# A change to a kernel

A Trainium2 kernel in raw Bass. Each change is traced through the code before it is run; then its result is given, and at the end why.

## The inputs

From the reference program:

~~~python
kernel_name = 'mk_xattn_ffn_d2_seqx_r8_4cc5ed'
~~~

The reference program's inputs, by name, type and shape:

~~~text
x: float32 [32, 128, 128]
ctx_1024: float32 [32, 128, 128]
mask_BxSxS2_ik1: int32 [32, 128, 128]
L0_xattn_Wq: float32 [128, 128]
L0_xattn_Wk: float32 [128, 128]
L0_xattn_Wv: float32 [128, 128]
L0_xattn_Wo: float32 [128, 128]
L0_ffn_W1: float32 [512, 128]
L0_ffn_b1: float32 [512]
L0_ffn_W2: float32 [128, 512]
L0_ffn_b2: float32 [128]
L1_xattn_Wq: float32 [128, 128]
L1_xattn_bq: float32 [128]
L1_xattn_Wk: float32 [32, 128]
L1_xattn_bk: float32 [32]
L1_xattn_Wv: float32 [32, 128]
L1_xattn_bv: float32 [32]
L1_xattn_Wo: float32 [128, 128]
L1_xattn_bo: float32 [128]
L1_xattn_ln_g: float32 [128]
L1_xattn_ln_b: float32 [128]
L1_ffn_wg_red: float32 [16, 128]
L1_ffn_wg: float32 [8, 16]
L1_ffn_w1: float32 [8, 128, 512]
L1_ffn_b1: float32 [8, 512]
L1_ffn_w2: float32 [8, 512, 128]
L1_ffn_b2: float32 [8, 128]
~~~

## The kernel

This version passes the check below. Parts that the changes do not touch are left out, as marked.

~~~python
from contextlib import ExitStack
import numpy as np
import concourse.bass as bass
from concourse import mybir
ALU = mybir.AluOpType
ACT = mybir.ActivationFunctionType
AX = mybir.AxisListType
F32 = mybir.dt.float32
BF16 = mybir.dt.bfloat16
F16 = mybir.dt.float16
I32 = mybir.dt.int32
B, S, D = 32, 128, 128
HEADS, DK = 16, 8
# ... lines 14 to 16 left out
EXPERTS, GATE = 8, 16
QUARTERS = 4
HQ = HEADS // QUARTERS
PAIR = 2 * S
PAIRS = B // 2
BODY = 6
# ... lines 23 to 25 left out
NB = (B - AHEAD) // BODY
QSLOT = (0, 0, 1, 0, 1, 2)
KSLOT = (0, 1, 0, 2, 1, 0)
SLOTS = len(QSLOT)
# ... lines 30 to 36 stand in the diff
RW = 2 * D + 4
SCORE_AT, TOKEN_AT = 2 * D, 2 * D + 1
TOKENS = B * S
# ... lines 40 to 44 left out
def build(nc, a, out):
    ctx = ExitStack()
    with ctx:
        def sb(name, shape, dt=F32):
            return ctx.enter_context(nc.sbuf_tensor(name, shape, dt))
        sems = {}
        def sem(name):
            if name not in sems:
                sems[name] = ctx.enter_context(nc.semaphore(name))
            return sems[name]
        def count(value):
            return max(value, 0) if isinstance(value, int) else value
        bank = [ctx.enter_context(nc.psum_tensor(f"bank{i}", [128, 512], F32)) for i in range(8)]
        SCORE = bank[0:2]
        SCORET = bank[2:4]
        PVOUT = bank[4]
        MAXT = bank[7][:, 256:320].bitcast(BF16)
# ... lines 62 to 67 stand in the diff
        eyeb = sb("eyeb", [128, 128], BF16)
        ones = sb("ones", [128, 128])
        warm = sb("warm", [128, 1])
# ... lines 71 to 93 left out
        mask = sb("mask", [128, BODY, 128], BF16)
# ... lines 95 to 102 left out
        rotB = [sb(f"rotB{i}", [128, PAIR]) for i in range(2)]
        full = [sb(f"full{i}", [128, PAIR]) for i in range(2)]
        rest = [sb(f"rest{i}", [128, PAIR]) for i in range(2)]
# ... lines 106 to 122 stand in the diff
        omv = sb("omv", [128, 2])
        orstd = sb("orstd", [128, 1])
        oln = sb("oln", [128, 128])
# ... lines 126 to 175 left out
        before = sb("before", [128, 128], BF16)
        onesb = sb("onesb", [128, 128], BF16)
        rows_d = nc.dram_tensor("expert_rows", [(EXPERTS + 1) * REGION, RW], F32, kind="Internal").ap()
        xd = a["x"].rearrange("b s d -> s b d")
        maskd = a["mask"].rearrange("b q k -> q b k")
# ... lines 181 to 186 stand in the diff
            (F1[:], a["F1"]), (F2[:], a["F2"].rearrange("(c p) n -> p c n", p=128)), (wgr[:], a["wg"]),
            (eyeb[:], a["eyeb"]), (negI[:], a["negI"]), (upper[:], a["upper"]),
# ... lines 189 to 228 left out
        def is_batch(t):
            return not isinstance(t, int) or 0 <= t < B
        def is_pair(p):
            return not isinstance(p, int) or 0 <= p < PAIRS
        def pair(k):
            return body["i"] * (BODY // 2) + k // 2
# ... lines 235 to 251 left out
        def _(sp):
# ... lines 253 to 258 left out
            def attention(L):
                T0, P0 = L * B, L * PAIRS
                n_kv = (HEADS, KV1)[L]
# ... lines 262 to 294 left out
                        sp.wait_ge(sem("negmaxT_ready"), t + T0 + 1)
# ... lines 296 to 356 left out
        def _(pe):
            pe.wait_ge(sem("first_loaded"), FIRST_LOADED)
            def quantize_sums():
                for i in range(2):
                    pe.wait_ge(sem("abs_summed"), count(i + 1))
                    nc.tensor.matmul(bank[i][:, 0:1], ones[:], qred[:, i:i + 1], start=True, stop=True).then_inc(sem("abs_total"), 1)
                pe.wait_ge(sem("gate_unit"), count(5))
                nc.tensor.transpose(bank[2][0:GATE, 0:EXPERTS], wgs[:, 1, :], eye[0:EXPERTS, 0:EXPERTS]).then_inc(sem("gate_T"), 1)
                pe.wait_ge(sem("quantized"), 2)
                pe.wait_ge(sem("gate_unitT"), 1)
            def attention(L):
# ... lines 368 to 380 stand in the diff
                def project_q(k, half):
                    p = pair(k)
                    if is_pair(p) and half <= 1 - L:
                        if half == 0:
                            pe.wait_ge(sem("xnT_ready"), p + P0 + 1)
                            if L == 0:
                                pe.wait_ge(sem("k_rotated"), count(2 * p))
                            else:
                                pe.wait_ge(sem("k_full"), p + P0)
                        mm = nc.tensor.matmul(QK[:, half * PAIR:(half + 1) * PAIR], W0[:, 1, :] if half else WQ, xnT[:],
                                              start=True, stop=True)
                        if half == 1 - L:
                            mm.then_inc(sem("q_projected"), 1)
                def project_k(k, half):
                    p, b = pair(k), turn(k)
                    if is_pair(p) and half <= 1 - L:
                        if half == 0:
# ... lines 398 to 400 left out
                            else:
                                pe.wait_ge(sem("q_full"), p + P0 + 1)
                        mm = nc.tensor.matmul(QK[0:m, half * PAIR:(half + 1) * PAIR], W0[:, 3, :] if half else WK, ctxT[b][:],
                                              start=True, stop=True)
                        if half == 1 - L:
                            mm.then_inc(sem("k_projected"), 1)
# ... lines 407 to 413 stand in the diff
                            o = VAL[:, h * 128:h * 128 + m]
                            mm = nc.tensor.matmul(o, ctxT[b][:, h * S:(h + 1) * S], WV, start=True, stop=(L == 0))
                            if L:
                                mm = nc.tensor.matmul(o, ones[0:1, :], rowsb[0:1, 0, 0:m], start=False, stop=True)
                        mm.then_inc(sem("v_projected"), 1)
                def scores(t, c, k):
                    if not is_batch(t):
                        return
                    pb, tb = turn(k), k % 2
                    if c == 0:
                        pe.wait_ge(sem(f"q_stacked{L}{pb}"), 16 * SLOTS * turns(k))
                        pe.wait_ge(sem(f"k_stacked{L}{pb}"), 16 * SLOTS * turns(k))
                        if L:
                            pe.wait_ge(sem("mask_made"), pair(k) + 1)
                    pe.wait_ge(sem("maxima"), count(4 * (t + T0) + c - 1))
                    o = SCORE[c % 2]
                    if L:
                        nc.tensor.matmul(o[:].rearrange("p (h k) -> p h k", h=HQ), negI[:],
                                         mask[:, k % BODY, :].unsqueeze(1).broadcast_to([128, HQ, 128]),
                                         start=True, stop=False, skip_group_check=True)
                    for i in range(HQ):
                        h = c * HQ + i
                        kv = h if L == 0 else c
                        mm = nc.tensor.matmul(o[:, i * 128:(i + 1) * 128], Qs[pb][0:TERMS, h, tb * S:(tb + 1) * S],
                                              Ks[pb][0:TERMS, kv, tb * S:(tb + 1) * S],
                                              start=(L == 0), stop=True, skip_group_check=bool(L))
                    mm.then_inc(sem("scores_ready"), 1)
                def scoresT(t, c, k):
                    if not is_batch(t):
                        return
# ... lines 444 to 450 stand in the diff
                                         negI[:].unsqueeze(1).broadcast_to([128, HQ, 128]),
                                         start=True, stop=False, skip_group_check=True)
                        mm = nc.tensor.matmul(o[:].rearrange("p (h q) -> p h q", h=HQ), Ks[pb][0:ROWS, c, tb * S:(tb + 1) * S],
                                              Qs[pb][0:ROWS, c * HQ:(c + 1) * HQ, tb * S:(tb + 1) * S],
                                              start=False, stop=True, skip_group_check=True)
                    else:
                        for i in range(HQ):
                            h = c * HQ + i
                            mm = nc.tensor.matmul(o[:, i * 128:(i + 1) * 128], Ks[pb][0:ROWS, h, tb * S:(tb + 1) * S],
                                                  Qs[pb][0:ROWS, h, tb * S:(tb + 1) * S], start=True, stop=True)
                    mm.then_inc(sem("scoresT_ready"), 1)
                def pv(t, c, k):
# ... lines 463 to 482 stand in the diff
                        pe.wait_ge(sem("negmax_split"), 4 * (t + T0) + 4)
                        pe.wait_ge(sem("negmaxT_ready"), count(t + T0))
                        nc.tensor.transpose(MAXT, negp[:].rearrange("p c h -> p (c h)"),
                                            eyeb[:]).then_inc(sem("negmax_transposed"), 1)
                def out_transpose(t):
                    if is_batch(t):
# ... lines 489 to 492 left out
                        pe.wait_ge(sem("outT_ready"), count(t + T0))
                        nc.tensor.transpose(OUTT, (onorm if L == 0 else oln)[:], eye[:]).then_inc(sem("out_transposed"), 1)
                def out_project(t):
                    if is_batch(t):
                        if is_batch(t + 3):
                            pe.wait_ge(sem("negmaxT_ready"), t + T0 + 4)
                        pe.wait_ge(sem("outT_ready"), t + T0 + 1)
                        mm = nc.tensor.matmul(OUTP, oT[:], WO, start=True, stop=(L == 0))
                        if L:
                            mm = nc.tensor.matmul(OUTP, ones[0:1, :], rowsb[0:1, 1, :], start=False, stop=True)
                        mm.then_inc(sem("out_projected"), 1)
                def project(j, half):
                    if j % 2 == 0:
                        project_q(j + 6, half)
                    else:
# ... lines 508 to 525 stand in the diff
                        project_v(j + 4)
# ... lines 527 to 533 stand in the diff
                    if is_pair(p):
                        pe.wait_ge(sem("f_xn_ready"), 2 * p + 2)
                        pe.wait_ge(sem("f_xnT_ready"), count(p - 1))
                        for h in range(2):
                            mm = nc.tensor.transpose(bank[b][:, h * S:(h + 1) * S], fxn[:, b, h, :], eye[:])
                        mm.then_inc(sem("f_transposed"), 1)
                def up(p, b):
                    if is_pair(p):
                        pe.wait_ge(sem("f_xnT_ready"), p + 1)
                        for c in range(FC):
                            if c % 2 == 0:
                                pe.wait_ge(sem("f_relu"), count(FC * (p - 1) + c + 2))
                            mm = nc.tensor.matmul(bank[2 + c // 2][:, c % 2 * PAIR:(c % 2 + 1) * PAIR], F1[:, c * 128:(c + 1) * 128],
                                                  fxnT[:, b, :], start=True, stop=True)
                            if c % 2 == 1:
                                mm.then_inc(sem("f_up"), 1)
                def down(p, b):
                    pe.wait_ge(sem("f_relu"), FC * (p + 1))
                    for h in range(2):
                        pe.wait_ge(sem("f_added"), count(2 * p + h - 1))
                        for c in range(FC):
                            mm = nc.tensor.matmul(bank[(4, 7)[h]][:, 0:128], hT[:, b, c, h * S:(h + 1) * S], F2[:, c, :],
                                                  start=(c == 0), stop=(c == FC - 1))
                        mm.then_inc(sem("f_down"), 1)
# ... lines 558 to 568 left out
            def gate():
                G = B // 4
                def transposes(g):
# ... lines 572 to 574 left out
                    for h in range(4):
                        mm = nc.tensor.transpose(bank[g % 2][:, h * S:(h + 1) * S], XR[:, 4 * g + h, 0:D], eye[:])
# ... lines 577 to 582 left out
                def logits(g):
                    pe.wait_ge(sem("m_reduced_read"), g + 1)
                    pe.wait_ge(sem("logits_centred"), count(g - 1))
                    for h in range(4):
                        mm = nc.tensor.matmul(bank[4 + g % 2][:, h * EXPERTS:(h + 1) * EXPERTS],
                                              xrT[g % 2][:, h * S:(h + 1) * S], wgT[:], start=True, stop=True)
                    mm.then_inc(sem("m_logits"), 1)
                def ranks(g):
# ... lines 591 to 594 left out
                    mm = nc.tensor.matmul(o, before[:], ch.rearrange("p t e -> p (t e)"), start=True, stop=False, skip_group_check=True)
                    for i in range(3):
                        mm = nc.tensor.matmul(o[:, (i + 1) * EXPERTS:].rearrange("p (t e) -> p t e", e=EXPERTS), onesb[:],
                                              ch[:, i:i + 1, :].broadcast_to([128, 3 - i, EXPERTS]),
                                              start=False, stop=(g == 0 and i == 2), skip_group_check=True)
                    if g:
                        pe.wait_ge(sem("summed"), g)
                        mm = nc.tensor.matmul(o.rearrange("p (t e) -> p t e", e=EXPERTS), onesb[:],
# ... lines 603 to 617 left out
            def experts():
                def step(j, r, turn):
# ... lines 620 to 624 left out
                    if not isinstance(j, int) or 0 <= j + 1 < BLOCKS:
# ... lines 626 to 628 left out
                        for c in range(FC):
                            mm = nc.tensor.matmul(bank[1 + n1][:, c * 128:(c + 1) * 128], W1e[n1][:, c * 128:(c + 1) * 128], bxT[n1],
                                                  start=True, stop=True)
                        mm.then_inc(sem("b_up"), 1)
                    if not isinstance(j, int) or 0 <= j < BLOCKS:
# ... lines 634 to 638 left out
                        for c in range(FC):
                            mm = nc.tensor.matmul(bank[4 + r][:, 0:D], bhT[r][:, c * 128:(c + 1) * 128],
# ... lines 641 to 657 left out
        def _(act):
            act.wait_ge(sem("ones_set"), 1)
            nc.scalar.activation(warm[:], ones[:, 0:1], ACT.Exp).then_inc(sem("warm"), 1)
            def attention(L):
                T0, P0 = L * B, L * PAIRS
                def evac_xnT(k):
                    p = pair(k)
                    if is_pair(p):
                        act.wait_ge(sem("xn_transposed"), p + P0 + 1)
                        act.wait_ge(sem("q_projected"), count(p + P0))
                        nc.scalar.copy(xnT[:], XNT).then_inc(sem("xnT_ready"), 1)
                def whole(k, which):
                    p = pair(k)
                    if is_pair(p):
                        m = (128, KV1 * DK)[which]
                        nm = "qk"[which]
                        act.wait_ge(sem(f"{nm}_projected"), p + P0 + 1)
                        act.wait_ge(sem(f"{nm}_pieces"), count(3 * (p + P0)))
                        nc.scalar.activation(full[which][0:m, :], QK[0:m, 0:PAIR], ACT.Identity, bias=cols[0:m, which:which + 1]
                                             ).then_inc(sem(f"{nm}_full"), 1)
                def high(k, which):
                    p = pair(k)
                    if is_pair(p):
                        m = 128 if L == 0 or which == 0 else KV1 * DK
                        nm = "qk"[which]
                        act.wait_ge(sem(f"{nm}_full"), p + P0 + 1)
                        act.wait_ge(sem(f"{nm}_stacked{L}{turn(k - 2)}"), count(16 * SLOTS * turns(k - 2)))
                        nc.scalar.copy(piece[which][0:m, 0, :], full[which][0:m, :]).then_inc(sem(f"{nm}_high"), 1)
                def values(k):
                    p = pair(k)
                    if is_pair(p):
                        n_kv = (HEADS, KV1)[L]
# ... lines 690 to 706 stand in the diff
                        if is_batch(t - 3):
                            act.wait_ge(sem("out_transposed"), (t + T0) - 2)
                        act.wait_ge(sem(f"max_rows{L}{k % 2}"), count(16 * pair(k)))
                        nc.scalar.copy(negpT[k % 2][:], MAXT[0:3 * HEADS, :]).then_inc(sem("negmaxT_ready"), 1)
                def evac_out(t):
                    if is_batch(t):
                        act.wait_ge(sem("out_transposed"), t + T0 + 1)
                        act.wait_ge(sem("out_projected"), count(t + T0))
                        if L == 0:
                            nc.scalar.copy(oT[:], OUTT).then_inc(sem("outT_ready"), 1)
                        else:
                            nc.scalar.activation(oT[:], OUTT, ACT.Identity, bias=cols[:, 3:4], scale=cols[:, 2:3]
                                                 ).then_inc(sem("outT_ready"), 1)
                def normalise(k):
                    p = pair(k)
                    if is_pair(p):
                        act.wait_ge(sem("shifted"), 2 * (p + P0) + 2)
                        act.wait_ge(sem("xn_transposed"), count(p + P0))
                        for i in range(2):
                            x = X[:, 2 * p + i, :] if isinstance(p, int) else X[:, bass.ds(p * 2 + i, 1), :].rearrange("p o d -> p (o d)")
                            nc.scalar.activation(xn[:, i, :], x, ACT.Identity, bias=shift[:, i:i + 1], scale=rstd[:, i:i + 1]
# ... lines 728 to 733 stand in the diff
                        high(j + 5, 0)
                        normalise(j + 7)
# ... lines 736 to 750 left out
            def ffn(early):
                def evac_xnT(p, b):
                    if is_pair(p):
                        act.wait_ge(sem("f_transposed"), p + 1)
                        act.wait_ge(sem("f_up"), count(2 * (p - 1)))
                        nc.scalar.copy(fxnT[:, b, :], bank[b][:, 0:PAIR]).then_inc(sem("f_xnT_ready"), 1)
# ... lines 757 to 819 left out
        def _(pool):
# ... lines 821 to 829 left out
            def rstd_of(name, index, n, mv_, rs_, depth=1):
                pool.wait_ge(sem(name + "_stats"), count(2 * n * (index + 1)))
                pool.wait_ge(sem(name), count(n * (index + 1 - depth)))
                nc.gpsimd.tensor_tensor(rs_, mv_[:, :, 1:2].rearrange("p n o -> p (n o)"), powers[:, 5:5 + n], ALU.add).then_inc(sem(name + "_rstd"), 1)
                pool.wait_ge(sem(name + "_rstd"), 2 * index + 1)
                nc.gpsimd.tensor_tensor(rs_, rs_, powers[:, 0:n], ALU.pow).then_inc(sem(name + "_rstd"), 1)
            def attention(L):
                T0, P0 = L * B, L * PAIRS
                def whole(k, which):
                    p = pair(k)
                    if is_pair(p):
                        nm = "qk"[which]
                        pool.wait_ge(sem(f"{nm}_rotated"), 2 * p + 2)
                        pool.wait_ge(sem(f"{nm}_pieces"), count(3 * (p + P0)))
                        nc.gpsimd.tensor_tensor(full[which][:], rotA[which][:], rotB[which][:], ALU.add).then_inc(sem(f"{nm}_full"), 1)
                def cut(k, which):
                    p = pair(k)
                    if is_pair(p):
                        nm = "qk"[which]
                        m = 128 if L == 0 or which == 0 else KV1 * DK
                        h, f, r, pc = (piece[which][0:m, 0, :], full[which][0:m, :], rest[which][0:m, :], piece[which])
                        pool.wait_ge(sem(f"{nm}_high"), p + P0 + 1)
                        nc.gpsimd.tensor_tensor(pc[0:m, 1, :], f, h, ALU.subtract).then_inc(sem(f"{nm}_pieces"), 1)
# ... lines 853 to 863 stand in the diff
                        pool.wait_ge(sem("out_centred"), count(t))
                        nc.gpsimd.tensor_tensor(orstd[:], omv[:, 1:2], powers[:, 5:6], ALU.add).then_inc(sem("out_rstd"), 1)
                        pool.wait_ge(sem("out_rstd"), 2 * t + 1)
                        nc.gpsimd.tensor_tensor(orstd[:], orstd[:], powers[:, 0:1], ALU.pow).then_inc(sem("out_rstd"), 1)
                def shift_of(p):
                    pool.wait_ge(sem("xn_ready_rstd"), 2 * (p + P0) + 2)
                    nc.gpsimd.tensor_tensor(shift[:], mv[:, :, 0], rstd[:], ALU.mult).then_inc(sem("shifted"), 1)
                    pool.wait_ge(sem("shifted"), 2 * (p + P0) + 1)
                    nc.gpsimd.tensor_tensor(shift[:], zero[:, 0:2], shift[:], ALU.subtract).then_inc(sem("shifted"), 1)
                def step(t, j):
                    k, which = (j + 4, 1) if j % 2 == 0 else (j + 5, 0)
                    if L == 0:
# ... lines 876 to 888 stand in the diff
            for i in range(3):
                nc.gpsimd.memset(Qs[i][0:TERMS], 0.0).then_inc(sem("stacks_cleared"), 1)
# ... lines 891 to 896 left out
            def ffn_rstd(p, b):
                if is_pair(p):
                    rstd_of("f_xn_ready", p, 2, fmv[:, b], frstd[:, b], 2)
            def ffn_bias(p):
                if is_pair(p):
                    pool.wait_ge(sem("f_xn_ready"), 2 * p + 2)
                    x = X[:, 2 * p:2 * p + 2, :] if isinstance(p, int) else X[:, bass.ds(p * 2, 2), :]
                    nc.gpsimd.tensor_tensor(x, x, rowsb[:, 2:3, :].broadcast_to([128, 2, 128]), ALU.add).then_inc(sem("f_biased"), 1)
# ... lines 905 to 916 left out
            nc.gpsimd.tensor_tensor(mrstd[:], mmv[:, :, 1], powers[:, 5:6].broadcast_to([128, B]), ALU.add).then_inc(sem("m_rstd"), 1)
# ... lines 918 to 942 left out
        def _(dve):
            nc.vector.memset(ones[:], 1.0).then_inc(sem("ones_set"), 1)
            nc.vector.memset(XR[:, :, SCORE_AT:RW], 0.0).then_inc(sem("tails_cleared"), 1)
# ... lines 946 to 953 stand in the diff
            def norm_stats(name, index, n, src, st_, mv_):
                for i in range(n):
                    nc.vector.bn_stats(st_[:, i, :], src(i)).then_inc(sem(name + "_stats"), 1)
# ... lines 957 to 960 left out
            def norm_apply(name, index, n, src, mv_, rs_, dst):
                dve.wait_ge(sem(name + "_rstd"), count(2 * (index + 1)))
                for i in range(n):
                    nc.vector.tensor_scalar(dst(i), src(i), mv_[:, i, 0:1], rs_[:, i:i + 1], ALU.subtract, ALU.mult
                                            ).then_inc(sem(name), 1)
            def attention(L):
                T0, P0 = L * B, L * PAIRS
                n_kv = (HEADS, KV1)[L]
                NORM = (2, 4)[L]
# ... lines 970 to 973 left out
                def x_stats(k):
                    p = pair(k)
                    if is_pair(p):
                        dve.wait_ge(sem("xn_ready"), count(2 * (p + P0)))
                        norm_stats("xn_ready", p + P0, 2, x_of(p), stats, mv)
                def rotate(k, which):
                    p = pair(k)
                    if not is_pair(p):
                        return
                    nm = "qk"[which]
                    dve.wait_ge(sem(f"{nm}_projected"), p + P0 + 1)
                    dve.wait_ge(sem(f"{nm}_full"), count(p + P0))
                    for tab, dst, off in ((cosT, rotA, 0), (sinT, rotB, PAIR)):
                        ins = nc.vector.tensor_tensor(
                            dst[which][:].rearrange("p (b s) -> p b s", b=2),
# ... lines 989 to 1009 stand in the diff
                        return
                    dve.wait_ge(sem(f"adj_loaded{turn(k)}"), 16 * turns(k))
                    dve.wait_ge(sem("scoresT_ready"), count(8 * (p + P0) - 16))
                    for i in range(2):
                        ins = nc.vector.scalar_tensor_tensor(mask[:, (k + i) % BODY, :], adj[turn(k)][:, i, :], 0.0, upper[:],
                                                             ALU.is_equal, ALU.max)
                    ins.then_inc(sem("mask_made"), 1)
                def maxima(t, c, k):
                    if is_batch(t):
                        dve.wait_ge(sem("scores_ready"), 4 * (t + T0) + c + 1)
                        nc.vector.tensor_reduce(negmax[:, k % 2, c * HQ:(c + 1) * HQ], SCORE[c % 2][:].rearrange("p (h k) -> p h k", h=HQ),
                                                AX.X, ALU.max, negate=True).then_inc(sem("maxima"), 1)
                def split_max_high(t, k):
                    if is_batch(t):
                        dve.wait_ge(sem("maxima"), 4 * (t + T0) + 4)
                        dve.wait_ge(sem("negmax_transposed"), count(t + T0))
                        nc.vector.tensor_copy(negp[:, 0, :], negmax[:, k % 2, :]).then_inc(sem("negmax_split"), 1)
                def split_max_rest(t, k):
                    if is_batch(t):
                        dve.wait_ge(sem("negmax_split"), 4 * (t + T0) + 1)
                        nm = negmax[:, k % 2, :]
                        nc.vector.tensor_tensor(negrest[:], nm, negp[:, 0, :], ALU.subtract).then_inc(sem("negmax_split"), 1)
# ... lines 1032 to 1052 stand in the diff
                        dve.wait_ge(sem(f"out_norm{L}"), NORM * t + 2)
                        nc.vector.bn_stats(ostat[:], onorm[:]).then_inc(sem(f"out_norm{L}"), 1)
                        dve.wait_ge(sem(f"out_norm{L}"), NORM * t + 3)
                        dve.sem_inc(sem("stats_seen"), 1)
                        nc.vector.bn_aggr(omv[:], ostat[:]).then_inc(sem(f"out_norm{L}"), 1)
                def centre_out(t):
                    if is_batch(t):
                        dve.wait_ge(sem("out_rstd"), 2 * t + 2)
# ... lines 1061 to 1071 stand in the diff
                        x = X[:, t, :] if isinstance(t, int) else X[:, bass.ds(t, 1), :].rearrange("p o d -> p (o d)")
                        nc.vector.tensor_tensor(x, x, OUTP, ALU.add).then_inc(sem("attn_added"), 1)
                def tile_stats(t):
                    if is_batch(t):
                        dve.wait_ge(sem("attn_added"), t + T0 + 1)
                        x = X[:, t, :] if isinstance(t, int) else X[:, bass.ds(t, 1), :].rearrange("p o d -> p (o d)")
                        st = mstats[:, t, :] if isinstance(t, int) else mstats[:, bass.ds(t, 1), :].rearrange("p o d -> p (o d)")
                        nc.vector.bn_stats(st, x).then_inc(sem("m_stats"), 1)
                def step(t, j):
# ... lines 1081 to 1083 left out
                    maxima(t + 2, 0, j + 2)
                    if L:
# ... lines 1086 to 1103 stand in the diff
                    norm_out(t - 1)
                    if L:
                        tile_stats(t - 3)
                    if L:
                        out_stats(t - 1)
                return step
            def ffn(early):
                def x_of(p):
                    if isinstance(p, int):
                        return lambda i: X[:, 2 * p + i, :]
                    return lambda i: X[:, bass.ds(p * 2 + i, 1), :].rearrange("p o d -> p (o d)")
                def stats_of(p, b):
                    if is_pair(p):
                        norm_stats("f_xn_ready", p, 2, x_of(p), fstats[:, b], fmv[:, b])
                def normalise(p, b):
                    if is_pair(p):
                        dve.wait_ge(sem("f_transposed"), count(p - 1))
                        norm_apply("f_xn_ready", p, 2, x_of(p), fmv[:, b], frstd[:, b], lambda i: fxn[:, b, i, :])
                def add(p):
                    dve.wait_ge(sem("f_biased"), p + 1)
                    for h in range(2):
                        dve.wait_ge(sem("f_down"), 2 * p + h + 1)
                        x = x_of(p)(h)
                        nc.vector.tensor_tensor(x, x, bank[(4, 7)[h]][:, 0:128], ALU.add).then_inc(sem("f_added"), 1)
# ... lines 1128 to 1139 left out
            def gate():
# ... lines 1141 to 1150 left out
                def choose(g):
                    tiles = slice(4 * g, 4 * g + 4)
                    src = bank[4 + g % 2][:, 0:4 * EXPERTS].rearrange("p (h e) -> p h e", h=4)
# ... lines 1154 to 1311 left out
def kernel(**inputs):
# ... lines 1313 to 1326 left out
    arrays = {
# ... lines 1328 to 1330 left out
        "eyeb": np.eye(128).astype(ml_dtypes.bfloat16),
        "negI": (np.eye(128) * MASKED).astype(ml_dtypes.bfloat16),
        "upper": np.triu(np.ones((128, 128)), 1).astype(ml_dtypes.bfloat16),
        "W1Q": g["L1_xattn_Wq"][order].T, "W1K": g["L1_xattn_Wk"][order1].T, "W1V": g["L1_xattn_Wv"].T, "W1O": g["L1_xattn_Wo"].T,
        "cols": cols, "bv": g["L1_xattn_bv"], "bo": g["L1_xattn_bo"], "b2": g["L0_ffn_b2"],
        "F1": g["L0_ffn_W1"].T, "F1b": g["L0_ffn_b1"].reshape(FC, 128).T, "F2": g["L0_ffn_W2"].T,
        "WG": g["L1_ffn_wg_red"].T, "wg": g["L1_ffn_wg"],
        "rank": (EXPERTS - np.arange(EXPERTS)).astype(np.float32),
        "M1": g["L1_ffn_w1"], "M1b": g["L1_ffn_b1"].reshape(EXPERTS, FC, 128).transpose(2, 0, 1), "M2": g["L1_ffn_w2"], "M2b": g["L1_ffn_b2"],
    }
    blanks = (DUMMIES + EXPERTS) * 128
    tails = np.zeros((blanks, RW - 2 * D), np.float32)
    tails[:, TOKEN_AT - 2 * D] = (TOKENS + np.arange(blanks, dtype=np.int32)).view(np.float32)
# ... lines 1344 to 1349 stand in the diff
    for name, v in arrays.items():
        v = np.ascontiguousarray(v)
# ... lines 1352 to 1356 left out
    return r.results[0]["out_0"][0:TOKENS].reshape(B, S, D)
~~~

## The check

Each version is built for the chip and then run in the instruction-level simulator with its race detector on. The run must end, and the outputs must be finite and agree with the reference within bounds. A version can fail by a data race, a semaphore race, a deadlock, NaN or inf, wrong values, a read of memory that it has not written, or a refusal by the build. The simulator fills memory that was never written with NaN and refuses most reads of bytes that still belong to an earlier tile.

## Change 1, to the kernel above

~~~diff
--- before.py
+++ after.py
@@ -30,7 +30,9 @@
 TERMS = 96
 ROWS = TERMS + 3
 VW = DK + 1
-VP = 3 * VW
+VCOL = 32
+GROUPS = 4
+PACKED = GROUPS * VW
 SCALE = float(1.0 / np.sqrt(np.float32(DK)))
 MASKED = -float(2.0 ** 100)
 LN_EPS = 1e-5
@@ -62,6 +64,7 @@
         XNT, VAL = bank[5][:, 0:PAIR], bank[5][:, PAIR:2 * PAIR]
         QK = bank[6]
         OUTT, OUTP = bank[7][:, 0:128], bank[7][:, 128:256]
+        HEADED = bank[7][:, 320:320 + QUARTERS * PACKED]
         XR = sb("XR", [128, B, RW])
         X = XR[:, :, D:2 * D]
         eye = sb("eye", [128, 128])
@@ -106,17 +109,14 @@
         piece = [sb(f"piece{i}", [128, 3, PAIR], BF16) for i in range(2)]
         Qs = [sb(f"Qs{i}", [128, HEADS, PAIR], BF16) for i in range(3)]
         Ks = [sb(f"Ks{i}", [128, HEADS, PAIR], BF16) for i in range(3)]
-        vfull = sb("vfull", [128, 2, 128])
-        vrest = sb("vrest", [128, 2, 128])
-        Vp = sb("Vp", [128, BODY, HEADS, 3, VW], BF16)
+        Vc = sb("Vc", [128, BODY, HEADS, VCOL])
+        gather = sb("gather", [128, PACKED])
         negmax = sb("negmax", [128, 2, HEADS])
         negrest = sb("negrest", [128, HEADS])
         negp = sb("negp", [128, 8, HEADS], BF16)
         negpT = [sb(f"negpT{i}", [3 * HEADS, 128], BF16) for i in range(2)]
         P32 = sb("P32", [128, QUARTERS, 512])
-        Ph = sb("Ph", [128, QUARTERS, 512], F16)
-        Pl = sb("Pl", [128, QUARTERS, 512], F16)
-        osum = sb("osum", [128, HEADS, VW])
+        outs = sb("outs", [128, QUARTERS, 128])
         rden = sb("rden", [128, HEADS])
         onorm = sb("onorm", [128, 128])
         ostat = sb("ostat", [128, 6])
@@ -181,6 +181,7 @@
         ctxd = a["ctxT"]
         first_loads = [
             (eye[:], a["eye"]), (W0[:], a["W0"].rearrange("n e m -> e n m")), (cosT[:], a["cosT"]), (sinT[:], a["sinT"]),
+            (gather[:], a["gather"]),
         ]
         first_loads += [(Ks[i][TERMS:ROWS], a["ones"]) for i in range(3)]
         other_loads = [
@@ -368,13 +369,14 @@
                 T0, P0 = L * B, L * PAIRS
                 n_kv = (HEADS, KV1)[L]
                 m = n_kv * DK
+                NORM = (2, 4)[L]
                 WQ, WK, WV, WO = ((W0[:, 0, :], W0[:, 2, :], W0[:, 4, :], W0[:, 5, :]) if L == 0 else
                                   (W1Q[:], W1K[:], W1V[:], W1O[:]))
                 def xn_transposes(k):
                     p = pair(k)
                     if is_pair(p):
                         pe.wait_ge(sem("xn_ready"), 2 * (p + P0) + 2)
-                        pe.wait_ge(sem("v_high"), count((p + P0) - 1))
+                        pe.wait_ge(sem("v_ready"), count((p + P0) - 1))
                         for b in range(2):
                             mm = nc.tensor.transpose(XNT[:, b * S:(b + 1) * S], xn[:, b, :], eye[:])
                         mm.then_inc(sem("xn_transposed"), 1)
@@ -407,7 +409,7 @@
                 def project_v(k):
                     p, b = pair(k), turn(k)
                     if is_pair(p):
-                        pe.wait_ge(sem("v_high"), count(p + P0))
+                        pe.wait_ge(sem("v_ready"), count(p + P0))
                         if is_pair(p + 1):
                             pe.wait_ge(sem("xnT_ready"), p + P0 + 2)
                         for h in range(2):
@@ -444,7 +446,7 @@
                     pb, tb = turn(k), k % 2
                     if c == 0:
                         pe.wait_ge(sem(f"max_rows{L}{tb}"), 16 * (pair(k) + 1))
-                    pe.wait_ge(sem("exp_done"), count(2 * (4 * (t + T0) + c - 1)))
+                    pe.wait_ge(sem("exp_done"), count(4 * (t + T0) + c - 1))
                     o = SCORET[c % 2]
                     if L:
                         nc.tensor.matmul(o[:].rearrange("p (h q) -> p h q", h=HQ), mask[:, k % BODY, :],
@@ -463,20 +465,23 @@
                     if not is_batch(t):
                         return
                     if c == 0:
-                        pe.wait_ge(sem("pv_read"), count(t + T0))
-                        pe.wait_ge(sem("v_split"), (pair(k) + P0) + 1)
-                    if c == 1:
-                        pe.wait_ge(sem("lows_dve"), t + T0 + 1)
-                    else:
-                        pe.wait_ge(sem("lows_pool"), 3 * (t + T0) + (1, 1, 2, 3)[c])
-                    pe.wait_ge(sem("exp_done"), 8 * (t + T0) + 2 * c + 2)
+                        pe.wait_ge(sem("outs_ready"), count(t + T0))
+                        pe.wait_ge(sem("v_ready"), (pair(k) + P0) + 1)
+                    pe.wait_ge(sem("exp_done"), 4 * (t + T0) + c + 1)
                     for i in range(HQ):
                         h = c * HQ + i
-                        for n, p in enumerate((Ph, Pl)):
-                            mm = nc.tensor.matmul(PVOUT[:, h * VP:(h + 1) * VP], p[:, c, i * 128:(i + 1) * 128],
-                                                  Vp[:, k % BODY, h if L == 0 else c, :, :].rearrange("p c e -> p (c e)"),
-                                                  start=(n == 0), stop=(n == 1))
+                        mm = nc.tensor.matmul(PVOUT[VCOL * i:VCOL * (i + 1), c * 128:(c + 1) * 128],
+                                              Vc[:, k % BODY, h if L == 0 else c, :], P32[:, c, i * 128:(i + 1) * 128],
+                                              start=True, stop=True)
                     mm.then_inc(sem("pv_done"), 1)
+                def regroup(t):
+                    if is_batch(t):
+                        pe.wait_ge(sem("outs_ready"), t + T0 + 1)
+                        pe.wait_ge(sem(f"out_norm{L}"), count(NORM * (t - 1) + 2))
+                        for c in range(QUARTERS):
+                            mm = nc.tensor.matmul(HEADED[:, c * PACKED:(c + 1) * PACKED], outs[:, c, :], gather[:],
+                                                  start=True, stop=True)
+                        mm.then_inc(sem("headed"), 1)
                 def max_transpose(t):
                     pe.wait_ge(sem("attn_added"), count((t + T0) - 3))
                     if is_batch(t):
@@ -508,18 +513,19 @@
                         project_k(j + 5, half)
                 def step(t, j):
                     scores(t + 2, 0, j + 2)
-                    pv(t - 1, 1, j - 1)
+                    pv(t - 1, 3, j - 1)
                     scoresT(t, 0, j)
                     project(j, 0)
                     scoresT(t, 1, j)
                     scores(t + 2, 1, j + 2)
-                    pv(t - 1, 2, j - 1)
+                    pv(t, 0, j)
                     project(j, 1)
                     scoresT(t, 2, j)
                     max_transpose(t + 1)
+                    regroup(t - 1)
                     scores(t + 2, 2, j + 2)
                     out_transpose(t - 2)
-                    pv(t - 1, 3, j - 1)
+                    pv(t, 1, j)
                     scoresT(t, 3, j)
                     scores(t + 2, 3, j + 2)
                     if j % 2 == 0:
@@ -527,7 +533,7 @@
                     else:
                         xn_transposes(j + 7)
                     out_project(t - 2)
-                    pv(t, 0, j)
+                    pv(t, 2, j)
                 return step
             def ffn(early):
                 def transposes(p, b):
@@ -690,17 +696,19 @@
                         src = VAL.rearrange("p (b n) -> p b n", b=2)[:, :, 0:n_kv * DK]
                         j = k % BODY
                         act.wait_ge(sem("v_projected"), p + P0 + 1)
-                        act.wait_ge(sem("v_split"), count(p + P0))
-                        nc.scalar.copy(vfull[:, :, 0:n_kv * DK], src).then_inc(sem("v_full"), 1)
                         act.wait_ge(sem("pv_done"), count(8 * (p + P0) - 16))
-                        nc.scalar.copy(Vp[:, j:j + 2, 0:n_kv, 0, 0:DK], src.rearrange("p b (h d) -> p b h d", d=DK)
-                                       ).then_inc(sem("v_high"), 1)
+                        nc.scalar.copy(Vc[:, j:j + 2, 0:n_kv, 0:DK], src.rearrange("p b (h d) -> p b h d", d=DK)
+                                       ).then_inc(sem("v_ready"), 1)
                 def exps(t, c):
                     if is_batch(t):
                         act.wait_ge(sem("scoresT_ready"), 4 * (t + T0) + c + 1)
                         act.wait_ge(sem("pv_done"), count(4 * (t + T0) + c - 3))
                         nc.scalar.activation(P32[:, c, :], SCORET[c % 2][:], ACT.Exp, scale=SCALE).then_inc(sem("exp_done"), 1)
-                        nc.scalar.activation(Ph[:, c, :], SCORET[c % 2][:], ACT.Exp, scale=SCALE).then_inc(sem("exp_done"), 1)
+                def evac_outs(t):
+                    if is_batch(t):
+                        act.wait_ge(sem("pv_done"), 4 * (t + T0) + 4)
+                        act.wait_ge(sem("headed"), count(t + T0))
+                        nc.scalar.copy(outs[:].rearrange("p c q -> p (c q)"), PVOUT[:]).then_inc(sem("outs_ready"), 1)
                 def evac_max(t, k):
                     if is_batch(t):
                         act.wait_ge(sem("negmax_transposed"), t + T0 + 1)
@@ -728,6 +736,7 @@
                                                  ).then_inc(sem("xn_ready"), 1)
                 def step(t, j):
                     exps(t, 0)
+                    evac_outs(t - 1)
                     if j % 2 == 0:
                         high(j + 4, 1)
                     else:
@@ -853,11 +862,6 @@
                         nc.gpsimd.tensor_tensor(r, f, h, ALU.subtract).then_inc(sem(f"{nm}_pieces"), 1)
                         pool.wait_ge(sem(f"{nm}_pieces"), 3 * (p + P0) + 2)
                         nc.gpsimd.tensor_tensor(pc[0:m, 2, :], r, pc[0:m, 1, :], ALU.subtract).then_inc(sem(f"{nm}_pieces"), 1)
-                def low(t, c):
-                    if is_batch(t):
-                        pool.wait_ge(sem("exp_done"), 8 * (t + T0) + 2 * c + 2)
-                        pool.wait_ge(sem("pv_done"), count(4 * (t + T0) + c - 3))
-                        nc.gpsimd.tensor_tensor(Pl[:, c, :], P32[:, c, :], Ph[:, c, :], ALU.subtract).then_inc(sem("lows_pool"), 1)
                 def out_rstd(t):
                     if is_batch(t):
                         pool.wait_ge(sem("out_norm1"), 4 * t + 4)
@@ -876,13 +880,10 @@
                         whole(k, which)
                     else:
                         out_rstd(t - 2)
-                    low(t - 1, 3)
-                    low(t, 0)
                     cut(k, which)
                     if j % 2 == 0 and is_pair(pair(j + 8)):
                         rstd_of("xn_ready", pair(j + 8) + P0, 2, mv, rstd[:])
                         shift_of(pair(j + 8))
-                    low(t, 2)
                 return step
             step = attention(0)
             run(step, -AHEAD)
@@ -946,8 +947,8 @@
             nc.vector.memset(onesb[:], 1.0).then_inc(sem("ones_set"), 1)
             nc.vector.memset(first[:], 0.0).then_inc(sem("ones_set"), 1)
             nc.vector.memset(negp[:], 0.0).then_inc(sem("ones_set"), 1)
-            nc.vector.memset(Vp[:, :, :, 1:3, DK], 0.0).then_inc(sem("ones_set"), 1)
-            nc.vector.memset(Vp[:, :, :, 0, DK], 1.0).then_inc(sem("ones_set"), 1)
+            nc.vector.memset(Vc[:, :, :, DK + 1:VCOL], 0.0).then_inc(sem("ones_set"), 1)
+            nc.vector.memset(Vc[:, :, :, DK], 1.0).then_inc(sem("ones_set"), 1)
             dve.wait_ge(sem("ones_set"), 6)
             nc.vector.memset(first[0:1, 2, EXPERTS:EXPERTS + 1], -128.0 * B).then_inc(sem("ones_set"), 1)
             dve.wait_ge(sem("ones_set"), 7)
@@ -989,21 +990,6 @@
                             QK[:, off:off + PAIR].rearrange("p (b s) -> p b s", b=2),
                             tab[:].unsqueeze(1).broadcast_to([128, 2, 128]), ALU.mult)
                         ins.then_inc(sem(f"{nm}_rotated"), 1)
-                def split_v(k):
-                    p, j = pair(k), k % BODY
-                    if not is_pair(p):
-                        return
-                    m = n_kv * DK
-                    f, r = vfull[:, :, 0:m], vrest[:, :, 0:m]
-                    def pieces(c):
-                        return Vp[:, j:j + 2, 0:n_kv, c, 0:DK]
-                    def heads(ap):
-                        return ap.rearrange("p b (h d) -> p b h d", d=DK)
-                    dve.wait_ge(sem("v_high"), p + P0 + 1)
-                    nc.vector.tensor_tensor(heads(r), heads(f), pieces(0), ALU.subtract).then_inc(sem("v_rest"), 1)
-                    nc.vector.tensor_tensor(pieces(1), heads(f), pieces(0), ALU.subtract).then_inc(sem("v_rest"), 1)
-                    dve.wait_ge(sem("v_rest"), 2 * (p + P0) + 2)
-                    nc.vector.tensor_tensor(pieces(2), heads(r), pieces(1), ALU.subtract).then_inc(sem("v_split"), 1)
                 def make_mask(k):
                     p = pair(k)
                     if not is_pair(p):
@@ -1032,21 +1018,17 @@
                         nc.vector.tensor_tensor(negp[:, 1, :], nm, negp[:, 0, :], ALU.subtract).then_inc(sem("negmax_split"), 1)
                         dve.wait_ge(sem("negmax_split"), 4 * (t + T0) + 3)
                         nc.vector.tensor_tensor(negp[:, 2, :], negrest[:], negp[:, 1, :], ALU.subtract).then_inc(sem("negmax_split"), 1)
-                def sum_pieces(t):
-                    if is_batch(t):
-                        dve.wait_ge(sem("pv_done"), 4 * (t + T0) + 4)
-                        nc.vector.tensor_reduce(osum[:], PVOUT[:, 0:HEADS * VP].rearrange("p (h c e) -> p h e c", c=3, e=VW),
-                                                AX.X, ALU.add).then_inc(sem("pv_read"), 1)
+                headed = HEADED.rearrange("p (h e) -> p h e", e=VW)
                 def denominators(t):
                     if is_batch(t):
-                        dve.wait_ge(sem("pv_read"), t + T0 + 1)
-                        nc.vector.reciprocal(rden[:], osum[:, :, DK:VW].rearrange("p h o -> p (h o)")).then_inc(sem(f"out_norm{L}"), 1)
+                        dve.wait_ge(sem("headed"), t + T0 + 1)
+                        nc.vector.reciprocal(rden[:], headed[:, :, DK:VW].rearrange("p h o -> p (h o)")).then_inc(sem(f"out_norm{L}"), 1)
                 def norm_out(t):
                     if is_batch(t):
                         if L == 0:
                             dve.wait_ge(sem("out_transposed"), count(t + T0))
                         dve.wait_ge(sem(f"out_norm{L}"), NORM * t + 1)
-                        nc.vector.tensor_tensor(onorm[:].rearrange("p (h d) -> p h d", d=DK), osum[:, :, 0:DK],
+                        nc.vector.tensor_tensor(onorm[:].rearrange("p (h d) -> p h d", d=DK), headed[:, :, 0:DK],
                                                 rden[:].unsqueeze(2).broadcast_to([128, HEADS, DK]), ALU.mult).then_inc(sem(f"out_norm{L}"), 1)
                 def out_stats(t):
                     if is_batch(t):
@@ -1061,11 +1043,6 @@
                         dve.wait_ge(sem("out_transposed"), count(t + T0))
                         nc.vector.tensor_scalar(oln[:], onorm[:], omv[:, 0:1], orstd[:], ALU.subtract, ALU.mult
                                                 ).then_inc(sem("out_centred"), 1)
-                def low(t, c):
-                    if is_batch(t):
-                        dve.wait_ge(sem("exp_done"), 8 * (t + T0) + 2 * c + 2)
-                        dve.wait_ge(sem("pv_done"), count(4 * (t + T0) + c - 3))
-                        nc.vector.tensor_tensor(Pl[:, c, :], P32[:, c, :], Ph[:, c, :], ALU.subtract).then_inc(sem("lows_dve"), 1)
                 def add_out(t):
                     if is_batch(t):
                         dve.wait_ge(sem("out_projected"), t + T0 + 1)
@@ -1086,18 +1063,14 @@
                         centre_out(t - 2)
                     if j % 2 == 0:
                         x_stats(j + 8)
-                    else:
-                        split_v(j + 3)
-                        if L:
-                            make_mask(j + 3)
+                    elif L:
+                        make_mask(j + 3)
                     maxima(t + 2, 1, j + 2)
                     if L == 0:
                         if j % 2 == 0:
                             rotate(j + 6, 0)
                         else:
                             rotate(j + 5, 1)
-                    low(t, 1)
-                    sum_pieces(t - 1)
                     maxima(t + 2, 2, j + 2)
                     denominators(t - 1)
                     maxima(t + 2, 3, j + 2)
@@ -1344,6 +1317,10 @@
     arrays["tails"] = tails
     arrays["before"] = np.triu(np.ones((128, 128)), 1).astype(ml_dtypes.bfloat16)
     arrays["ones"] = np.ones((ROWS - TERMS, HEADS, PAIR), ml_dtypes.bfloat16)
+    gather = np.zeros((GROUPS, VCOL, GROUPS, VW), np.float32)
+    for group in range(GROUPS):
+        gather[group, np.arange(VW), group, np.arange(VW)] = 1.0
+    arrays["gather"] = gather.reshape(128, PACKED)
     arrays["blk"] = np.arange(BLOCKS, dtype=np.float32)
     nc = bacc.Bacc("TRN2", target_bir_lowering=False, num_devices=1)
     feeds, aps = {}, {}
~~~

### Trace

1. Hunks in order.
- Constants: `VCOL=32`, `GROUPS=4`, `PACKED=36`.
- `HEADED` is bank 7, columns 320 to 464, beside `OUTT`, `OUTP` and `MAXT`.
- SBUF: `Vc`, `gather` and `outs` replace `vfull`, `vrest`, `Vp`, `Ph`, `Pl` and `osum`.
- `gather` joins `first_loads`.
- PE: waits are renamed to `v_ready`; `exp_done` becomes one per quarter; `pv` writes transposed blocks in bank 4; `regroup` is new; the `pv` order shifts.
- ACT: `values` writes `Vc`; `exps` is single; `evac_outs` is new.
- Pool and DVE: `low`, `split_v` and `sum_pieces` go. The memsets change, and `denominators` and `norm_out` read `HEADED`.
- Host: the `gather` matrix.

2. Space. Added per partition: `Vc` 6·16·32·4 = 12288, `outs` 2048, `gather` 144. Removed: `Vp` 5184, `vfull` and `vrest` 2048, `Ph` and `Pl` 8192, `osum` 576. The net is −1520 bytes.

3. Is the new `pv` legal and correct? lhsT is `Vc[:, j, h, :]` [128, 32] and rhs is `P32` [128, 128], both fp32. The output is partitions 32i to 32i+32, columns c·128, which the skill's TensorE page allows as a column tile. Each element has one `start=True, stop=True` matmul, so clearing bits in a quadrant loses nothing. Row 32i+e of quarter c holds value e of head 4c+i, and row 32i+8 holds the denominator.

4. Does `regroup` restore the layout? `outs[:, c, :]` is [K=128, M=128 queries] and `gather` is [128, 36] with ones at (32g+e, 9g+e). Output column c·36+9g+e is head 4c+g, entry e, and `HEADED.rearrange("p (h e) -> p h e", e=VW)` has 16·9 = 144 columns. The values are right. Column 464 is within 512.

5. Is every byte of `Vc` written? `[DK+1:VCOL]` gets 0, `[DK]` gets 1, and `values` writes `0:DK`. The two memsets replace two with the same two increments, so `wait_ge(sem("ones_set"), 6)` keeps its count. `gather` is loaded with the first loads. The line defining `FIRST_LOADED` is left out, so whether it follows the list length is not visible.

6. Do the counts for `P32` and bank 2/3 hold? `exps(t,c)` waits for `pv_done` 4t+c−3, which is pv(t−1,c). `scoresT(t,c)` waits for `exp_done` 4t+c−1, which is exps(t,c−2), the previous user of that bank. At t=0, c=0 and 1 the count clips to 0; at t=5, c=3 it is 22, exps(5,1). `pv(t,c)` waits for 4t+c+1. The PE issues pv(t−1,3), pv(t,0), pv(t,1), pv(t,2), so `pv_done` grows in index order.

7. Is there a cycle? evac_outs(t−1) needs `pv_done` 4t, from pv(t−1,3) early in PE step t, whose exp came in ACT step t−1. It needs `headed` t−1, from regroup(t−2) in PE step t−1. pv(t,0) waits for `outs_ready` t, supplied by that evacuation. regroup(t−1) wants norm_out(t−2), from DVE step t−1. `values` at pair p waits for 8p−16; for p=3 that is 8, tiles 0 and 1, which are the slots being reused. No cycle shows, and bank 4 is handed between PE and ACT with waits both ways.

8. Bank 7 now has more users. The Trainium skill's PSUM page says two engines may not touch one bank × quadrant at once, even in disjoint columns. The kept waits serialise the old users: evac_max(t) waits for `out_transposed` t−2, out_project(t) waits for `negmaxT_ready` t+4, and max_transpose waits for `attn_added`. `MAXT`, `OUTT` and `OUTP` are disjoint bytes, so these cross-waits guard the bank.

9. Does evac_max(t+1) overlap regroup(t−1)? The PE issues max_transpose(t+1), then regroup(t−1), then out_transpose(t−2). evac_max(t+1) waits for `out_transposed` t−1+T0, which is out_transpose(t−2), later than regroup in PE order, and matmuls complete in order. At t=5: evac_max(6) waits for 4, given by out_transpose(3), after regroup(4). That is ordered. At t=1, evac_max(2) has `is_batch(-1)` false, so the wait is skipped. Its other waits are `negmax_transposed` 3 and `max_rows`, neither of which follows regroup(0). regroup(0) waits for `outs_ready` 1 and `out_norm0` 0, not for evac_max(2). ACT reads `MAXT` partitions 0 to 47 while PE may write `HEADED` on all 128: unordered.

10. Does the steady state have the same fault with the DVE? denominators(t−1) waits only for `wait_ge(sem("headed"), t + T0)` and reads bank 7. It follows maxima(t+2,2), which waits for scores(t+2,2). The PE goes from scores(t+2,2) directly to out_transpose(t−2), writing `OUTT` in bank 7. At t=5: the DVE reduces scores(7,2), then reads `HEADED` of tile 4; the PE after scores(7,2) transposes tile 3 into bank 7. The printed wait is `outT_ready` 3, which says nothing of the DVE. Lines 489 to 492 are left out but unchanged; the old code's `denominators` read SBUF `osum`, so no wait was needed there for it.

11. norm_out(t−1) waits in L=0 for `out_transposed` t−1, which orders it after out_transpose(t−2). Against out_project(t−2), writing `OUTP`, there is no wait: that matmul wants `negmaxT_ready` and `outT_ready`, not `out_norm`. evac_out(t−2), an ACT read of `OUTT`, is equally unordered with norm_out(t−1). In the old code norm_out read `osum`, and `sum_pieces` read bank 4.

12. The overwrite of `HEADED` itself is guarded: regroup(t−1) waits for `out_norm` NORM·(t−2)+2, the norm_out(t−2) read. At t=1 the value is 0 for NORM=2 and clips to 0 for NORM=4. The bytes are safe; the bank is not.

13. Operands: `reciprocal` has one PSUM input, and `norm_out` has one PSUM input and `rden` in SBUF, both legal. Pool touches no PSUM. Removed semaphores `v_split`, `v_high`, `pv_read`, `lows_dve` and `lows_pool` have no surviving wait in the printed lines.

14. Weighing: arithmetic, counts and space hold. The fault met first is on bank 7. At t=1 regroup(0) is unordered with evac_max(2), and from the first out_transpose onward denominators and norm_out read the bank while the PE writes it with nothing between. The forecast is a PSUM bank conflict reported as a data race; the remaining doubt is how strictly disjoint columns of a bank are checked.

Verdict before the run: it fails with a data race (chance of passing: 24 in 100).

### Result

The version failed with a data race.

~~~text
PsumBankConflict: PSUM bank conflict (core 0): Activation READ(bank7) and the earlier PE WRITE(bank7) both use PSUM bank 7, partitions 0-31, and nothing orders them: the earlier instruction is PE instruction #144 and engine Activation is only synchronized with PE instructions through #140.
Prior Instruction I-1480 :  PE Matmult out=[dt.float32@bank7_set+428:[[512, 128], [1, 36]]] in=[dt.float32@gather_set:[[36, 128], [1, 36]], dt.float32@outs_set+384:[[512, 128], [1, 128]]] start_tensor_calc=True stop_tensor_calc=True tile_size=(128, 128) tile_position=(0, 0)  update:S[headed]++1
Current Instruction I-6649 : ACT TensorCopy wait:S[max_rows00]>=16 out=[dt.bfloat16@negpT0_set:[[128, 48], [1, 128]]] in=[dt.bfloat16@bank7_set+512:[[1024, 48], [1, 128]]]  update:S[negmaxT_ready]++1
~~~

## Trying a fix

Step 9: the message's prior write is `regroup(0)`'s last matmul (`outs_set+384`, column 428, #144); `S[max_rows00]>=16` marks `evac_max(2)`, ordered only through #140. Steps 10 and 11 share the slip: `HEADED` must leave bank 7, with every bank 4 handover awaited.

~~~diff
--- before.py
+++ after.py
@@ -65,5 +65,5 @@
         QK = bank[6]
         OUTT, OUTP = bank[7][:, 0:128], bank[7][:, 128:256]
-        HEADED = bank[7][:, 320:320 + QUARTERS * PACKED]
+        HEADED = bank[4][:, 0:QUARTERS * PACKED]
         XR = sb("XR", [128, B, RW])
         X = XR[:, :, D:2 * D]
@@ -118,4 +118,5 @@
         P32 = sb("P32", [128, QUARTERS, 512])
         outs = sb("outs", [128, QUARTERS, 128])
+        osum = sb("osum", [128, HEADS, VW])
         rden = sb("rden", [128, HEADS])
         onorm = sb("onorm", [128, 128])
@@ -466,5 +467,5 @@
                         return
                     if c == 0:
-                        pe.wait_ge(sem("outs_ready"), count(t + T0))
+                        pe.wait_ge(sem("pv_read"), count(t + T0))
                         pe.wait_ge(sem("v_ready"), (pair(k) + P0) + 1)
                     pe.wait_ge(sem("exp_done"), 4 * (t + T0) + c + 1)
@@ -519,9 +520,9 @@
                     scoresT(t, 1, j)
                     scores(t + 2, 1, j + 2)
+                    regroup(t - 1)
                     pv(t, 0, j)
                     project(j, 1)
                     scoresT(t, 2, j)
                     max_transpose(t + 1)
-                    regroup(t - 1)
                     scores(t + 2, 2, j + 2)
                     out_transpose(t - 2)
@@ -1019,8 +1020,12 @@
                         dve.wait_ge(sem("negmax_split"), 4 * (t + T0) + 3)
                         nc.vector.tensor_tensor(negp[:, 2, :], negrest[:], negp[:, 1, :], ALU.subtract).then_inc(sem("negmax_split"), 1)
-                headed = HEADED.rearrange("p (h e) -> p h e", e=VW)
+                headed = osum[:]
+                def read_heads(t):
+                    if is_batch(t):
+                        dve.wait_ge(sem("headed"), t + T0 + 1)
+                        nc.vector.tensor_copy(osum[:].rearrange("p h e -> p (h e)"), HEADED).then_inc(sem("pv_read"), 1)
                 def denominators(t):
                     if is_batch(t):
-                        dve.wait_ge(sem("headed"), t + T0 + 1)
+                        dve.wait_ge(sem("pv_read"), t + T0 + 1)
                         nc.vector.reciprocal(rden[:], headed[:, :, DK:VW].rearrange("p h o -> p (h o)")).then_inc(sem(f"out_norm{L}"), 1)
                 def norm_out(t):
@@ -1067,4 +1072,5 @@
                         make_mask(j + 3)
                     maxima(t + 2, 1, j + 2)
+                    read_heads(t - 1)
                     if L == 0:
                         if j % 2 == 0:
~~~

Bank 4 now passes from `pv` to `evac_outs`, `regroup`, one DVE copy into `osum`, then the next `pv`, each handover with a wait; bank 7 keeps its old users. `osum` adds 576 bytes, leaving the net at −944. The copy needs only `scores(t + 2, 1)` and `regroup(t - 1)`, both before `pv(t, 0)`, and precedes `rotate`, so no cycle shows. Left-out steps, or a second fault behind this one, are the remaining risk. Chance of passing: 82 in 100.

The patched version passed the check.

The run confirms the whole patch, not each hunk alone, and it was not run on a chip. It cures the fault: `HEADED` leaves bank 7, and `pv_read` holds the next `pv(t, 0)` behind the DVE copy. It gives up the direct reads of `HEADED` by `denominators` and `norm_out`, and `pv(t, 0)` no longer comes before `regroup(t - 1)` without waiting for a DVE read. "The copy needs only" is too narrow: the DVE first passes `x_stats`, `make_mask` or `centre_out`.

## Why change 1 failed

The deciding rule, in the message and on the skill's PSUM page, is that two engines may not use one bank × quadrant unordered, disjoint bytes or not. Before the change `denominators` and `norm_out` read `osum` in SBUF, and no `regroup` wrote bank 7.

By that page, an overlap on a chip raises `PSUM_COLLISION` and can return wrong data to the reader. Whether the two would coincide in time is not run.

The trace in hindsight. The forecast of the trace was right, and step 9 decided it. The result settles the doubt left in step 14: disjoint columns of one bank do count.

The second fault, DVE reads of `HEADED` against PE writes of `OUTT` and `OUTP` in steps 10 and 11, was not reached by the failing run. Its `out_transpose` half rests partly on the left-out lines 489 to 492; the `out_project` half is printed. The patched version does not have it, since `HEADED` is in bank 4 and the DVE reads it once, into `osum`. Step 5's `FIRST_LOADED` and step 7's place for the last exp of a tile also rest on unprinted lines.

To carry over. When a change puts a new PSUM operand into free columns of a bank already in use, check it against every other engine's access to that bank and quadrant, including the first trips where a guard such as `is_batch(t - 3)` drops the wait that orders the steady state.
